# Pacing of the layer-1 table clearing on the sync engine during the layer-0 edge phase

A Trainium2 kernel in raw Bass, reviewed for correctness before it was run.

## The reference

~~~python
import numpy as np
import jax
import jax.numpy as jnp
def _softmax(x, axis=-1):
    return jax.nn.softmax(x, axis=axis)
def _gelu(x):
    return jax.nn.gelu(x, approximate=True)
def _silu(x):
    return jax.nn.silu(x)
def _sigmoid(x):
    return jax.nn.sigmoid(x)
def _layernorm(x, axis=-1, eps=1e-05):
    m = jnp.mean(x, axis=axis, keepdims=True)
    v = jnp.var(x, axis=axis, keepdims=True)
    return (x - m) / jnp.sqrt(v + eps)
def _scatter_add(tgt, idx, src, axis=0):
    return tgt.at[idx].add(src)
def _segment_sum(src, seg, n):
    return jax.ops.segment_sum(src, seg, n)
kernel_name = 'mk_gnn_resnorm_d2_gnn_r32_3a46ba'
def setup_inputs(seed: int=0):
    np.random.seed(seed)
    _w = jnp.asarray
    def _rec_inputs():
        import jax
        import jax.numpy as jnp
        _gk = jax.random.key(seed)
        x = -0.000202 + 1 * jax.random.normal(jax.random.fold_in(_gk, 1), (50000, 160), jnp.float32)
        src = jax.random.randint(jax.random.fold_in(_gk, 2), (25000,), 0, 50000, jnp.int32)
        dst = jax.random.randint(jax.random.fold_in(_gk, 3), (25000,), 0, 50000, jnp.int32)
        _o = jnp.argsort(dst, stable=True)
        src = src[_o]
        dst = dst[_o]
        edge_attr_16 = -0.000191324 + 0.999809 * jax.random.normal(jax.random.fold_in(_gk, 12), (25000, 16), jnp.float32)
        edge_attr_4 = 0.0012443 + 1.0001 * jax.random.normal(jax.random.fold_in(_gk, 13), (25000, 4), jnp.float32)
        edge_attr_64 = 0.000127647 + 1.00004 * jax.random.normal(jax.random.fold_in(_gk, 14), (25000, 64), jnp.float32)
        node_vec1 = jax.random.uniform(jax.random.fold_in(_gk, 15), (50000, 1), jnp.float32, 0.0, 1)
        return (x, src, dst, edge_attr_16, edge_attr_4, edge_attr_64, node_vec1)
    x, src, dst, edge_attr_16, edge_attr_4, edge_attr_64, node_vec1 = _rec_inputs()
    def _L0_gnn_setup():
        import jax, jax.numpy as jnp
        import numpy as np
        N, E = (1250, 20000)
        S_IN, V_IN = (64, 32)
        S_MID, V_MID = (96, 128)
        S_OUT, V_OUT = (96, 32)
        R = 64
        FC_HID = 64
        W_NUMEL = 64 + 64 + 32 + 32 + 32
        NUM_NEIGHBORS = 16.0
        def _inv(d):
            return 1.0 / jnp.sqrt(jnp.float32(d))
        def _forward(node_features, node_attr, edge_attr, edge_scalars, lin1_ws, lin1_wv, fc_w1, fc_w2, sc_ws, sc_wv, lin2_ws, lin2_wv, edge_src, edge_dst):
            n = node_features.shape[0]
            s = node_features[:, :S_IN]
            v = node_features[:, S_IN:].reshape(n, V_IN, 3)
            a = node_attr
            sc_s = s @ sc_ws * a * _inv(S_IN)
            sc_v = jnp.einsum('nci,cd->ndi', v, sc_wv) * a[:, :, None] * _inv(V_IN)
            h_s = s @ lin1_ws * a * _inv(S_IN)
            h_v = jnp.einsum('nci,cd->ndi', v, lin1_wv) * a[:, :, None] * _inv(V_IN)
            hid = jax.nn.silu(edge_scalars @ fc_w1 * _inv(R))
            w = hid @ fc_w2 * _inv(FC_HID)
            w1, w2, w3, w4, w5 = jnp.split(w, [64, 128, 160, 192], axis=-1)
            es = h_s[edge_src]
            ev = h_v[edge_src]
            e0 = edge_attr[:, :1]
            e1 = edge_attr[:, 1:4]
            m_s1 = w1 * es * e0
            m_s2 = w4 * jnp.einsum('eci,ei->ec', ev, e1) * _inv(3)
            m_v1 = (w2 * es)[:, :, None] * e1[:, None, :]
            m_v2 = w3[:, :, None] * ev * e0[:, :, None]
            m_v3 = w5[:, :, None] * jnp.cross(ev, e1[:, None, :]) * _inv(2)
            mid_s = jnp.concatenate([m_s1, m_s2], axis=-1)
            mid_v = jnp.concatenate([m_v1, m_v2, m_v3], axis=1)
            inv_nn = 1.0 / jnp.sqrt(jnp.float32(NUM_NEIGHBORS))
            agg_s = jax.ops.segment_sum(mid_s, edge_dst, num_segments=n) * inv_nn
            agg_v = jax.ops.segment_sum(mid_v, edge_dst, num_segments=n) * inv_nn
            o_s = agg_s @ lin2_ws * a * _inv(S_MID)
            o_v = jnp.einsum('nci,cd->ndi', agg_v, lin2_wv) * a[:, :, None] * _inv(V_MID)
            pre_s = sc_s + o_s
            pre_v = sc_v + o_v
            scalars = jax.nn.silu(pre_s[:, :64])
            gates = jax.nn.sigmoid(pre_s[:, 64:96])
            gated = gates[:, :, None] * pre_v
            return jnp.concatenate([scalars, gated.reshape(n, 3 * V_OUT)], axis=-1)
        key = jax.random.key(seed)
        ks = jax.random.split(key, 13)
        return {'node_features': jax.random.normal(ks[0], (N, S_IN + 3 * V_IN), jnp.float32), 'node_attr': jnp.ones((N, 1), jnp.float32), 'edge_src': jax.random.randint(ks[1], (E,), 0, N), 'edge_dst': jax.random.randint(ks[2], (E,), 0, N), 'edge_attr': jax.random.normal(ks[3], (E, 4), jnp.float32), 'edge_scalars': jax.random.normal(ks[4], (E, R), jnp.float32), 'lin1_ws': jax.random.normal(ks[5], (S_IN, S_IN), jnp.float32), 'lin1_wv': jax.random.normal(ks[6], (V_IN, V_IN), jnp.float32), 'fc_w1': jax.random.normal(ks[7], (R, FC_HID), jnp.float32), 'fc_w2': jax.random.normal(ks[8], (FC_HID, W_NUMEL), jnp.float32), 'sc_ws': jax.random.normal(ks[9], (S_IN, S_OUT), jnp.float32), 'sc_wv': jax.random.normal(ks[10], (V_IN, V_OUT), jnp.float32), 'lin2_ws': jax.random.normal(ks[11], (S_MID, S_OUT), jnp.float32), 'lin2_wv': jax.random.normal(ks[12], (V_MID, V_OUT), jnp.float32)}
    _L0_gnn_all = _L0_gnn_setup()
    _L0_gnn_in = {k: v for k, v in _L0_gnn_all.items() if k in ('lin1_ws', 'lin1_wv', 'fc_w1', 'fc_w2', 'sc_ws', 'sc_wv', 'lin2_ws', 'lin2_wv')}
    del _L0_gnn_all
    def _L1_gnn_setup():
        import jax, jax.numpy as jnp
        import numpy as np
        N = 625
        E = 10000
        MUL0 = 64
        MUL1 = 32
        FC_IN = 16
        FC_H = 64
        WNUM = 192
        key = jax.random.key(seed)
        ks = jax.random.split(key, 16)
        return {'x': jax.random.normal(ks[0], (N, MUL0 + 3 * MUL1), jnp.float32), 'node_attr': jnp.ones((N, 1), jnp.float32), 'edge_scalars': jax.random.normal(ks[1], (E, FC_IN), jnp.float32), 'edge_attr_sh': jax.random.normal(ks[2], (E, 4), jnp.float32), 'edge_src': jax.random.randint(ks[3], (E,), 0, N), 'edge_dst': jax.random.randint(ks[4], (E,), 0, N), 'Wfc1': jax.random.normal(ks[5], (FC_IN, FC_H), jnp.float32), 'Wfc2': jax.random.normal(ks[6], (FC_H, WNUM), jnp.float32), 'Wsc0': jax.random.normal(ks[7], (MUL0, MUL0), jnp.float32), 'Wsc1': jax.random.normal(ks[8], (MUL1, MUL1), jnp.float32), 'Wl1_0': jax.random.normal(ks[9], (MUL0, MUL0), jnp.float32), 'Wl1_1': jax.random.normal(ks[10], (MUL1, MUL1), jnp.float32), 'Wl2_s': jax.random.normal(ks[11], (MUL0 + MUL1, MUL0), jnp.float32), 'Wl2_v': jax.random.normal(ks[12], (MUL0 + MUL1, MUL1), jnp.float32), 'Wa': 0.1 * jax.random.normal(ks[13], (MUL0 + MUL1, 1), jnp.float32)}
    _L1_gnn_all = _L1_gnn_setup()
    _L1_gnn_in = {k: v for k, v in _L1_gnn_all.items() if k in ('Wfc1', 'Wfc2', 'Wsc0', 'Wsc1', 'Wl1_0', 'Wl1_1', 'Wl2_s', 'Wl2_v', 'Wa')}
    del _L1_gnn_all
    return {'x': x, 'src': src, 'dst': dst, 'edge_attr_16': edge_attr_16, 'edge_attr_4': edge_attr_4, 'edge_attr_64': edge_attr_64, 'node_vec1': node_vec1, 'L0_gnn_lin1_ws': _L0_gnn_in['lin1_ws'], 'L0_gnn_lin1_wv': _L0_gnn_in['lin1_wv'], 'L0_gnn_fc_w1': _L0_gnn_in['fc_w1'], 'L0_gnn_fc_w2': _L0_gnn_in['fc_w2'], 'L0_gnn_sc_ws': _L0_gnn_in['sc_ws'], 'L0_gnn_sc_wv': _L0_gnn_in['sc_wv'], 'L0_gnn_lin2_ws': _L0_gnn_in['lin2_ws'], 'L0_gnn_lin2_wv': _L0_gnn_in['lin2_wv'], 'L1_gnn_Wfc1': _L1_gnn_in['Wfc1'], 'L1_gnn_Wfc2': _L1_gnn_in['Wfc2'], 'L1_gnn_Wsc0': _L1_gnn_in['Wsc0'], 'L1_gnn_Wsc1': _L1_gnn_in['Wsc1'], 'L1_gnn_Wl1_0': _L1_gnn_in['Wl1_0'], 'L1_gnn_Wl1_1': _L1_gnn_in['Wl1_1'], 'L1_gnn_Wl2_s': _L1_gnn_in['Wl2_s'], 'L1_gnn_Wl2_v': _L1_gnn_in['Wl2_v'], 'L1_gnn_Wa': _L1_gnn_in['Wa']}
def reference(x, src, dst, edge_attr_16, edge_attr_4, edge_attr_64, node_vec1, L0_gnn_lin1_ws, L0_gnn_lin1_wv, L0_gnn_fc_w1, L0_gnn_fc_w2, L0_gnn_sc_ws, L0_gnn_sc_wv, L0_gnn_lin2_ws, L0_gnn_lin2_wv, L1_gnn_Wfc1, L1_gnn_Wfc2, L1_gnn_Wsc0, L1_gnn_Wsc1, L1_gnn_Wl1_0, L1_gnn_Wl1_1, L1_gnn_Wl2_s, L1_gnn_Wl2_v, L1_gnn_Wa):
    import jax
    import jax.numpy as jnp
    def _L0_gnn_ref(node_features, node_attr, edge_src, edge_dst, edge_attr, edge_scalars, lin1_ws, lin1_wv, fc_w1, fc_w2, sc_ws, sc_wv, lin2_ws, lin2_wv):
        import jax, jax.numpy as jnp
        import numpy as np
        N, E = (1250, 20000)
        S_IN, V_IN = (64, 32)
        S_MID, V_MID = (96, 128)
        S_OUT, V_OUT = (96, 32)
        R = 64
        FC_HID = 64
        W_NUMEL = 64 + 64 + 32 + 32 + 32
        NUM_NEIGHBORS = 16.0
        def _inv(d):
            return 1.0 / jnp.sqrt(jnp.float32(d))
        def _forward(node_features, node_attr, edge_attr, edge_scalars, lin1_ws, lin1_wv, fc_w1, fc_w2, sc_ws, sc_wv, lin2_ws, lin2_wv, edge_src, edge_dst):
            n = node_features.shape[0]
            s = node_features[:, :S_IN]
            v = node_features[:, S_IN:].reshape(n, V_IN, 3)
            a = node_attr
            sc_s = s @ sc_ws * a * _inv(S_IN)
            sc_v = jnp.einsum('nci,cd->ndi', v, sc_wv) * a[:, :, None] * _inv(V_IN)
            h_s = s @ lin1_ws * a * _inv(S_IN)
            h_v = jnp.einsum('nci,cd->ndi', v, lin1_wv) * a[:, :, None] * _inv(V_IN)
            hid = jax.nn.silu(edge_scalars @ fc_w1 * _inv(R))
            w = hid @ fc_w2 * _inv(FC_HID)
            w1, w2, w3, w4, w5 = jnp.split(w, [64, 128, 160, 192], axis=-1)
            es = h_s[edge_src]
            ev = h_v[edge_src]
            e0 = edge_attr[:, :1]
            e1 = edge_attr[:, 1:4]
            m_s1 = w1 * es * e0
            m_s2 = w4 * jnp.einsum('eci,ei->ec', ev, e1) * _inv(3)
            m_v1 = (w2 * es)[:, :, None] * e1[:, None, :]
            m_v2 = w3[:, :, None] * ev * e0[:, :, None]
            m_v3 = w5[:, :, None] * jnp.cross(ev, e1[:, None, :]) * _inv(2)
            mid_s = jnp.concatenate([m_s1, m_s2], axis=-1)
            mid_v = jnp.concatenate([m_v1, m_v2, m_v3], axis=1)
            inv_nn = 1.0 / jnp.sqrt(jnp.float32(NUM_NEIGHBORS))
            agg_s = jax.ops.segment_sum(mid_s, edge_dst, num_segments=n) * inv_nn
            agg_v = jax.ops.segment_sum(mid_v, edge_dst, num_segments=n) * inv_nn
            o_s = agg_s @ lin2_ws * a * _inv(S_MID)
            o_v = jnp.einsum('nci,cd->ndi', agg_v, lin2_wv) * a[:, :, None] * _inv(V_MID)
            pre_s = sc_s + o_s
            pre_v = sc_v + o_v
            scalars = jax.nn.silu(pre_s[:, :64])
            gates = jax.nn.sigmoid(pre_s[:, 64:96])
            gated = gates[:, :, None] * pre_v
            return jnp.concatenate([scalars, gated.reshape(n, 3 * V_OUT)], axis=-1)
        return _forward(node_features, node_attr, edge_attr, edge_scalars, lin1_ws, lin1_wv, fc_w1, fc_w2, sc_ws, sc_wv, lin2_ws, lin2_wv, edge_src, edge_dst)
    def _L1_gnn_ref(x, node_attr, edge_scalars, edge_attr_sh, edge_src, edge_dst, Wfc1, Wfc2, Wsc0, Wsc1, Wl1_0, Wl1_1, Wl2_s, Wl2_v, Wa):
        import jax, jax.numpy as jnp
        import numpy as np
        N = 625
        E = 10000
        MUL0 = 64
        MUL1 = 32
        FC_IN = 16
        FC_H = 64
        WNUM = 192
        n = x.shape[0]
        x0 = x[:, :MUL0]
        x1 = x[:, MUL0:].reshape(n, MUL1, 3)
        a = node_attr
        h = jax.nn.silu(edge_scalars @ (Wfc1 / jnp.sqrt(jnp.float32(FC_IN))))
        w = h @ (Wfc2 / jnp.sqrt(jnp.float32(FC_H)))
        w0 = w[:, :64]
        w1 = w[:, 64:128]
        w2 = w[:, 128:160]
        w3 = w[:, 160:192]
        inv8 = 1.0 / jnp.sqrt(jnp.float32(MUL0))
        inv32 = 1.0 / jnp.sqrt(jnp.float32(MUL1))
        sc = jnp.concatenate([x0 @ Wsc0 * a * inv8, (jnp.einsum('num,uv->nvm', x1, Wsc1) * a[..., None] * inv32).reshape(n, 3 * MUL1)], axis=1)
        f0 = x0 @ Wl1_0 * a * inv8
        f1 = jnp.einsum('num,uv->nvm', x1, Wl1_1) * a[..., None] * inv32
        e0 = f0[edge_src]
        e1 = f1[edge_src]
        sh0 = edge_attr_sh[:, :1]
        sh1 = edge_attr_sh[:, 1:4]
        mid0 = w0 * e0 * sh0
        mid1 = w3 * jnp.einsum('eum,em->eu', e1, sh1) / jnp.sqrt(3.0)
        mid2 = w1[:, :, None] * e0[:, :, None] * sh1[:, None, :]
        mid3 = w2[:, :, None] * e1 * sh0[:, :, None]
        cnt = jnp.clip(jax.ops.segment_sum(jnp.ones(edge_dst.shape, x.dtype), edge_dst, num_segments=n), 1.0)
        def smean(v):
            s = jax.ops.segment_sum(v, edge_dst, num_segments=n)
            return s / cnt.reshape((n,) + (1,) * (v.ndim - 1))
        n0, n1 = (smean(mid0), smean(mid1))
        n2, n3 = (smean(mid2), smean(mid3))
        scal = jnp.concatenate([n0, n1], axis=1)
        vec = jnp.concatenate([n2, n3], axis=1)
        inv96 = 1.0 / jnp.sqrt(jnp.float32(MUL0 + MUL1))
        alpha = scal @ Wa * a * inv96
        out_s = scal @ Wl2_s * a * inv96
        out_v = jnp.einsum('num,uv->nvm', vec, Wl2_v) * a[..., None] * inv96
        conv = jnp.concatenate([out_s, out_v.reshape(n, 3 * MUL1)], axis=1)
        return sc + alpha * conv
    x = _layernorm(x + _L0_gnn_ref(x, node_vec1, src, dst, edge_attr_4, edge_attr_64, L0_gnn_lin1_ws, L0_gnn_lin1_wv, L0_gnn_fc_w1, L0_gnn_fc_w2, L0_gnn_sc_ws, L0_gnn_sc_wv, L0_gnn_lin2_ws, L0_gnn_lin2_wv), axis=-1)
    x = _layernorm(x + _L1_gnn_ref(x, node_vec1, edge_attr_16, edge_attr_4, src, dst, L1_gnn_Wfc1, L1_gnn_Wfc2, L1_gnn_Wsc0, L1_gnn_Wsc1, L1_gnn_Wl1_0, L1_gnn_Wl1_1, L1_gnn_Wl2_s, L1_gnn_Wl2_v, L1_gnn_Wa), axis=-1)
    return x
_drawn_inputs = setup_inputs
def setup_inputs(seed=0):
    import zlib
    import numpy as np
    out = dict(_drawn_inputs(seed))
    spreads = {}
    factors = {'edge_attr_16': 8.0,
     'edge_attr_4': 3.036,
     'edge_attr_64': 3.385,
     'L0_gnn_lin1_ws': 4.077,
     'L0_gnn_lin1_wv': 4.765,
     'L0_gnn_fc_w1': 3.394,
     'L0_gnn_fc_w2': 3.194,
     'L0_gnn_lin2_ws': 4.682,
     'L0_gnn_lin2_wv': 4.319,
     'L1_gnn_Wfc1': 8.0,
     'L1_gnn_Wfc2': 8.0,
     'L1_gnn_Wl1_0': 8.0,
     'L1_gnn_Wl1_1': 8.0,
     'L1_gnn_Wl2_s': 8.0,
     'L1_gnn_Wl2_v': 8.0,
     'L1_gnn_Wa': 8.0}
    for name, (base, spread) in spreads.items():
        noise = np.random.default_rng([zlib.crc32(name.encode()), seed]).standard_normal(out[name].shape)
        drawn = base * np.exp(spread * noise) if base else spread * noise
        out[name] = jnp.asarray(drawn.astype(out[name].dtype))
    for name, factor in factors.items():
        out[name] = (out[name] * factor).astype(out[name].dtype)
    return out
~~~

## The kernel before

This version passed the check below.

Parts that the change does not touch are left out, as marked.

~~~python
import math
import numpy as np
import concourse.bass as bass
from concourse import mybir
from contextlib import ExitStack
F32 = mybir.dt.float32
I32 = mybir.dt.int32
ALU = mybir.AluOpType
ACT = mybir.ActivationFunctionType
P = 128
N, E = 50000, 25000
S, V = 64, 32
D = S + 3 * V
M = S + 2 * V
PAIR = 2 * P
NP = -(-E // PAIR)
T = 4
GROUP = T * P
NG = -(-N // GROUP)
N_PAD = NG * GROUP
ROWS = N_PAD + PAIR
H = 64
EPS = 1e-5
WARM = [6, 6]
LAYERS = [
# ... lines 26 to 28 left out
PACK = [("fc1_0", 2 * H), ("fc1_1", 2 * H), ("fc2_0", 224), ("fc2_1", 192),
# ... lines 30 to 36 left out
PACKED = at_
def wait_count(eng, sem, n):
    if not isinstance(n, int) or n > 0:
        eng.wait_ge(sem, n)
def run_stages(eng, base, count, depth, stages, unroll=4):
    assert (count - depth) % unroll == 0
    for k in range(base, base + depth):
        for lag, f in stages:
            if k - lag >= base:
                f(k - lag, k - lag - base, (k - lag) % unroll)
    with eng.Fori(base + depth, base + count - unroll + 1, unroll) as i:
        for r in range(unroll):
            for lag, f in stages:
                f(i + (r - lag), i + (r - lag - base), (base + depth + r - lag) % unroll)
    for k in range(base + count, base + count + depth):
        for lag, f in stages:
            if k - lag < base + count:
                f(k - lag, k - lag - base, (k - lag) % unroll)
def landed(j, turn, ring, per=16):
    return (j - turn) * (per // ring) + per
def stored(n, turn, per=16):
    return per * len(range(turn, n, 4))
RING = 8
def program(nc, A, out):
    ctx = ExitStack()
    with ctx:
        def sb(name, shape, dt=F32):
            return ctx.enter_context(nc.sbuf_tensor(name, shape, dt))
# ... lines 65 to 68 left out
        def edge2(name, shape, dt=F32):
            return [sb(f"{name}{u}", shape, dt) for u in range(2)] * (RING // 2)
        def edge4(name, shape, dt=F32):
            return [sb(f"{name}{u}", shape, dt) for u in range(4)] * (RING // 4)
        def sem(name):
            return ctx.enter_context(nc.semaphore(name))
        def sem4(name):
            return [sem(f"{name}{u}") for u in range(4)]
        def dram(name, shape):
            return nc.dram_tensor(name, shape, F32, kind="Internal").ap()
        x1_rows = dram("x1_rows", (N_PAD, D))
        table = [dram(f"table{l}", (ROWS, LAYERS[l]["ROW"])) for l in range(2)]
        ident = sb("ident", [P, P])
        weights = sb("weights", [P, PACKED])
        def packed(name, rows=P):
            return weights[0:rows, PLACE[name]]
        fc1 = [packed("fc1_0"), packed("fc1_1", 32)]
        fc2 = [packed(f"fc2_{l}") for l in range(2)]
        lin1_m = [packed(f"lin1_m{l}") for l in range(2)]
        lin1_z = [packed(f"lin1_z{l}", 2 * V) for l in range(2)]
        mapA = [packed(f"mapA{l}") for l in range(2)]
        mapB = [packed(f"mapB{l}") for l in range(2)]
        mapC = packed("mapC", 3 * V)
        self_m = [packed(f"self_m{l}") for l in range(2)]
        self_z = [packed(f"self_z{l}") for l in range(2)]
        zeros = sb("zeros", [P, 16 * 192])
        earlier = sb("earlier", [P, PAIR])
        spare_row = sb("spare_row", [P, NP, 2])
        spare_i = sb("spare_i", [P, NP, 2], I32)
        minus_half = sb("minus_half", [P, T])
        quarter = sb("quarter", [P, T])
        dst_all = sb("dst_all", [P, NP * 2], I32)
        attr_all = sb("attr_all", [P, NP * 2, 6])
        ea_all = sb("ea_all", [P, NP * 2, 6])
        row_all = sb("row_all", [P, NP * 2], I32)
        dst_f = sb("dst_f", [P, NP * 2])
        to_spare = sb("to_spare", [P, NP * 2])
        a_all = sb("a_all", [P, NG, T])
        src_all = sb("src_all", [P, NP * 2], I32)
        xg = [sb(f"xg{u}", [P, 2, D + 1]) for u in range(RING)]
        attrT = edge4("attrT", [P, P])
        dst_row = edge4("dst_row", [P, PAIR], I32)
        xgT = edge2("xgT", [P, 3, P])
        xz = edge2("xz", [P, 2, V])
        hidT = edge2("hidT", [P, P])
        hs = edge2("hs", [P, 2, D + 2 * V])
        mid = edge2("mid", [P, 2, 352])
        midT = edge2("midT", [P, 6, P])
        msg = [edge2(f"msg{l}_", [P, 2, LAYERS[l]["ROW"]]) for l in range(2)]
        pe1 = edge2("pe1", [P, 2, 3 * V])
        same0 = edge4("same0", [P, P])
        same1 = edge4("same1", [P, PAIR])
        sums = edge4("sums", [P, 2, 192])
        prod = edge2("prod", [P, 2, 3 * V])
        crossA = edge2("crossA", [P, 2, 3 * V])
        crossB = edge2("crossB", [P, 2, 3 * V])
        dot = edge2("dot", [P, 2, V])
        is_later = edge2("is_later", [P, 2])
        step = edge2("step", [P, 2])
        junk = sb("junk", [P, 3 * P])
        xT = four("xT", [M, GROUP])
        zT = four("zT", [T * V, P])
        x1g = four("x1g", [P, T, D])
        x1z = two("x1z", [P, T, V])
        tab = four("tab", [P, T, 192])
        gate = two("gate", [P, T, 96])
        res = four("res", [P, T, D])
        stats = two("stats", [P, T, 6])
        mean2, apart, squares, apart2, var_in, var_e, neg_mean = [
            sb(n, [P, T]) for n in ("mean2", "apart", "squares", "apart2", "var_in", "var_e", "neg_mean")]
        rstd = four("rstd", [P, T])
        shift = four("shift", [P, T])
        y = four("y", [P, T, D])
        small = two("small", [P, T, 4])
        W1 = LAYERS[1]["ROW"]
        tab1 = [t_[:, :, :].rearrange("p t c -> p (t c)")[:, 0:T * W1].rearrange("p (t c) -> p t c", c=W1) for t_ in tab]
        ps = ctx.enter_context(nc.psum_tensor("ps", [P, 8 * 512], F32))
        def bank(b, n=512):
            return ps[:, b * 512:b * 512 + n]
        xgT_ps = bank(0, 384).rearrange("p (k e) -> p k e", k=3)
        hidT_ps = bank(1)[:, 384:512]
        h_ps = bank(1, 2 * D).rearrange("p (t c) -> p t c", t=2)
        w_ps = [ps[:, 1024:2048].rearrange("p (t c) -> p t c", t=2)[:, :, 0:L["W"]] for L in LAYERS]
        midT_ps = bank(4, 768).rearrange("p (k e) -> p k e", k=6)
        o_ps = [bank(6, 2 * (L["SO"] + 128)).rearrange("p (t c) -> p t c", t=2) for L in LAYERS]
        sum_ps = [bank(7, 2 * L["ROW"]).rearrange("p (t c) -> p t c", t=2) for L in LAYERS]
        n0_ps = [ps[:, u * 1024:(u + 1) * 1024].rearrange("p (b c) -> p b c", b=2)[:, :, 0:384]
                 .rearrange("p b (t c) -> p b t c", t=2) for u in range(2)]
        x0_ps = [bank(4 + 2 * u).rearrange("p (t c) -> p t c", t=T) for u in range(2)]
        z0_ps = [bank(5 + 2 * u, T * V).rearrange("p (t c) -> p t c", t=T) for u in range(2)]
        x1T_ps = [bank(2 * u) for u in range(2)]
        z1T_ps = [bank(2 * u + 1, P) for u in range(2)]
        n1_ps = [ps[:, (2 + u) * 1024:(3 + u) * 1024].rearrange("p (b c) -> p b c", b=2)[:, :, 0:2 * D]
                 .rearrange("p b (t c) -> p b t c", t=2) for u in range(2)]
        n0_ps, x0_ps, z0_ps, x1T_ps, z1T_ps, n1_ps = [b * 2 for b in (n0_ps, x0_ps, z0_ps, x1T_ps, z1T_ps, n1_ps)]
        s_w = sem("weights_loaded")
        s_all = sem("edge_arrays_loaded")
        s_fill = sem("weights_cleared")
        s_scaled = sem("weights_scaled")
        s_pconst = sem("pool_constants_made")
        s_step = sem("constants_step")
        s_zero = [sem(f"table{l}_zeroed") for l in range(2)]
        s_src = sem("src_loaded")
        s_attr = sem4("attr_loaded") * 2
        s_drow = sem4("dst_row_loaded") * 2
        s_gather = [sem(f"rows_gathered{u}") for u in range(RING)]
        s_scat = sem4("sums_scattered")
        s_sptick = sem("sp_waited")
        s_atick = sem("act_waited")
        s_dtick = sem("dve_waited")
        s_xz = sem("z_gathered_together")
        s_xgT = sem("xg_turned")
        s_xgTsb = sem("xg_turned_copied")
        s_hid = sem("hidden_done")
        s_hidsb = sem("hidden_copied")
        s_h = sem("h_done")
        s_hs = sem("h_copied")
        s_wd = sem("edge_weights_done")
        s_ea = sem("edge_attr_scaled")
        s_prod = sem("dot_products_ready")
        s_dot1 = sem("dot_first_sum")
        s_dot2 = sem("dot_second_sum")
        s_cross = sem("cross_difference")
        s_mid = sem("products_ready")
        s_midT = sem("products_turned")
        s_midTsb = sem("products_turned_copied")
        s_o = sem("second_map_done")
        s_ms = sem("message_scalars_ready")
        s_pe1 = sem("message_vector_part")
        s_mv = sem("message_vectors_ready")
        s_dstf = sem("dst_as_float")
        s_tsp = sem("spare_distance")
        s_same = sem("same_dst_ready")
        s_later = sem("later_edges_marked")
        s_stepd = sem("step_to_spare_row")
        s_row = sem("table_rows_ready")
        s_sum = sem("pair_summed")
        s_sumsb = sem("pair_sums_copied")
        s_nxT = sem4("turned_x_loaded")
        s_nx = sem4("node_inputs_loaded")
        s_z1 = sem("self_connection_added")
        s_nT = sem("nodes_turned")
        s_nTsb = sem("nodes_turned_copied")
        s_np = sem("self_connection_done")
        s_xb = sem("x_turned_back")
        s_added = sem("table_row_added")
        s_scgate = sem("gates_scaled")
        s_gate = sem("gates_ready")
        s_f = sem("gated_ready")
        s_res = sem("residual_ready")
        s_bn = sem("stats_ready")
        s_p1, s_p2, s_p3, s_p4 = [sem(f"variance_step{n}") for n in range(4)]
        s_rstd = sem("rstd_ready")
        s_shift = sem("shift_ready")
        s_y = sem("y_ready")
        s_store = sem4("y_stored")
        s_q1 = sem("count_step1")
        s_q2 = sem("count_step2")
        s_q3 = sem("count_step3")
        s_q4 = sem("count_step4")
        s_q5 = sem("factor_ready")
        i96 = 1 / math.sqrt(96.0)
        scales = [
            (fc1[0][:, :], 1 / 8), (fc1[1][:, :], 1 / 4),
            (fc2[0][:, 0:160], 1 / 8), (fc2[0][:, 160:192], 1 / 8 / math.sqrt(3.0)),
            (fc2[0][:, 192:224], 1 / 8 / math.sqrt(2.0)),
            (fc2[1][:, 0:160], 1 / 8), (fc2[1][:, 160:192], 1 / 8 / math.sqrt(3.0)),
            (mapA[0][:, 0:96], i96 / 4), (mapA[0][:, 96:128], 1 / math.sqrt(128.0) / 4),
            (mapB[0][:, :], 1 / math.sqrt(128.0) / 4), (mapC[:, :], 1 / math.sqrt(128.0) / 4),
            (mapA[1][:, :], i96), (mapB[1][:, :], i96)]
        for l in range(2):
            SG = LAYERS[l]["SG"]
            v32 = 1 / math.sqrt(32.0)
            scales += [(lin1_m[l][:, 0:S], 1 / 8), (lin1_m[l][:, S:M], v32), (lin1_z[l][:, :], v32),
                       (self_m[l][:, 0:SG], 1 / 8), (self_m[l][:, SG:SG + 2 * V], v32), (self_z[l][:, :], v32)]
        block = ctx.enter_context(nc.Block())
        @block.sync
        def _(sp):
            sp.dma_start(src_all[:, :], A["src_col"]).then_inc(s_src, 16)
            sp.dma_start(weights[:, :], A["weights"]).then_inc(s_w, 16)
            sp.dma_start(dst_all[:, :], A["dst_col"]).then_inc(s_all, 16)
            sp.dma_start(attr_all[:, :, :].rearrange("p a b -> p (a b)"), A["attr6"]).then_inc(s_all, 16)
            sp.dma_start(a_all[:, :, :].rearrange("p g t -> p (g t)"), A["a_node"]).then_inc(s_all, 16)
            for l in range(2):
                base = l * NP
                def load_attr(j, m, u):
                    wait_count(sp, s_hid, j - 3)
                    R2 = 2 * LAYERS[l]["R"]
                    sp.dma_start(attrT[u][0:R2, :], A[f"attrT{l}"][bass.ds(m, 1)].rearrange("a k e -> k (a e)")).then_inc(s_attr[u], 16)
                def load_dst_row(j, m, u):
                    wait_count(sp, s_same, j - 3)
                    sp.dma_start(dst_row[u][:, :], A["dst_row"][bass.ds(m, 1), :].partition_broadcast(P)).then_inc(s_drow[u], 16)
                def clear_table0(j, m, u):
                    if isinstance(m, int) and m == 3:
                        sp.wait_ge(s_fill, 1)
                        W0 = LAYERS[0]["ROW"]
                        for k in range(25):
                            n = min(2048, ROWS - k * 2048)
                            sp.dma_start(table[0][k * 2048:k * 2048 + n, :].rearrange("(p r) c -> p (r c)", p=P),
                                         zeros[:, 0:n // P * W0]).then_inc(s_zero[0], 16)
                def clear_table1(j, m, u):
                    sp.dma_start(table[1][bass.ds(m * GROUP, GROUP), :].rearrange("(p t) c -> p (t c)", t=T),
                                 zeros[:, 0:T * LAYERS[1]["ROW"]]).then_inc(s_zero[1], 16)
                assert NP == NG
                run_stages(sp, base, NP, 10, [(0, load_attr), (0, load_dst_row)] + [(0, clear_table0), (4, clear_table1)] * (l == 0), RING)
                W = LAYERS[l]["ROW"]
                def load_turned(g, m, u):
                    wait_count(sp, s_xb, g - 3)
                    sp.dma_start(xT[u][:, :], A["xT"][bass.ds(m, 1)].rearrange("a k n -> k (a n)")).then_inc(s_nxT[u], 16)
                    sp.dma_start(zT[u][:, :], A["zT"][bass.ds(m, 1)].rearrange("a k n -> k (a n)")).then_inc(s_nxT[u], 16)
                def load_x1(g, m, u):
                    wait_count(sp, s_z1, g - 3 - NG)
                    sp.sem_inc(s_sptick, 1)
                    sp.dma_start(x1g[u][:, :, :].rearrange("p t c -> p (t c)"),
                                 x1_rows[bass.ds(m * GROUP, GROUP), :].rearrange("(p t) c -> p (t c)", t=T)).then_inc(s_nxT[u], 32)
                def load_table(g, m, u):
                    if isinstance(m, int) and m == 0:
                        for v in range(4):
                            sp.wait_ge(s_scat[v], stored((l + 1) * NP, v, 32))
                    wait_count(sp, s_res, g - 3)
                    sp.sem_inc(s_sptick, 1)
                    sp.dma_start(tab[u][:, :, :].rearrange("p t c -> p (t c)")[:, 0:T * W],
                                 table[l][bass.ds(m * GROUP, GROUP), :].rearrange("(p t) c -> p (t c)", t=T)).then_inc(s_nx[u], 16)
                if l == 0:
                    run_stages(sp, 0, NG, 10, [(0, load_turned), (2, load_table)])
                    sp.dma_start(table[1][N_PAD:ROWS, :].rearrange("(p t) c -> p (t c)", p=P),
                                 zeros[:, 0:2 * LAYERS[1]["ROW"]]).then_inc(s_zero[1], 16)
                else:
                    for u in range(4):
                        sp.wait_ge(s_store[u], stored(NG, u))
                    run_stages(sp, NG, NG, 10, [(0, load_x1), (2, load_table)])
            for u in range(4):
                sp.wait_ge(s_store[u], stored(2 * NG, u))
        @block.gpsimd
        def _(pool):
            nc.gpsimd.memset(ident[:, :], 0.0)
            nc.gpsimd.memset(earlier[:, :], 1.0)
            nc.gpsimd.memset(minus_half[:, :], -0.5)
            nc.gpsimd.memset(quarter[:, :], 0.25)
            nc.gpsimd.iota(spare_i[:, :, :], pattern=[[0, NP], [P, 2]], base=N_PAD, channel_multiplier=1).then_inc(s_step, 1)
            pool.wait_ge(s_step, 1)
            nc.gpsimd.affine_select(out=ident[:, :], in_=ident[:, :], compare_op=ALU.not_equal, fill=1.0,
                                    base=0, pattern=[[-1, P]], channel_multiplier=1)
            nc.gpsimd.affine_select(out=earlier[:, P:PAIR], in_=earlier[:, P:PAIR], compare_op=ALU.is_gt, fill=0.0,
                                    base=0, pattern=[[-1, P]], channel_multiplier=1)
            nc.gpsimd.tensor_copy(spare_row[:, :, :], spare_i[:, :, :]).then_inc(s_pconst, 1)
            for l in range(2):
                rows, width = (A["x_rows"], D + 1) if l == 0 else (x1_rows, D)
                def gather(j):
                    wait_count(pool, s_xgT, j - RING + 1)
                    if l == 0:
                        wait_count(pool, s_ea, j - RING + 1)
                    for t in range(2):
                        at = (j - l * NP) * 2 + t
                        pool.indirect_dma_start(
                            out=xg[j % RING][:, t, 0:width], out_offset=None, in_=rows,
                            in_offset=bass.IndirectOffsetOnAxis(ap=src_all[:, at:at + 1], axis=0)).then_inc(s_gather[j % RING], 16)
                def scatter(j):
                    pool.wait_ge(s_sumsb, j + 1)
                    if l == 0:
                        pool.wait_ge(s_row, j + 1)
                    if j > 0:
                        pool.wait_ge(s_scat[(j - 1) % 4], landed(j - 1, (j - 1) % 4, 4, 32))
                    if j == l * NP:
                        pool.wait_ge(s_zero[l], 16 * (25 if l == 0 else NG + 1))
                    W = LAYERS[l]["ROW"]
                    for t in range(2):
                        at = (j - l * NP) * 2 + t
                        pool.indirect_dma_start(
                            out=table[l], out_offset=bass.IndirectOffsetOnAxis(ap=row_all[:, at:at + 1], axis=0),
                            in_=sums[j % 4][:, t, 0:W], in_offset=None, compute_op=ALU.add).then_inc(s_scat[j % 4], 16)
                if l == 0:
                    pool.wait_ge(s_src, 16)
                else:
                    for u in range(4):
                        pool.wait_ge(s_store[u], stored(NG, u))
                for k in range(l * NP, (l + 1) * NP + RING):
                    if k < (l + 1) * NP:
                        gather(k)
                    if k - RING >= l * NP:
                        scatter(k - RING)
                def powers(g, m, u):
                    st = stats[u]
                    tt, ts = nc.gpsimd.tensor_tensor, nc.gpsimd.tensor_scalar
                    pool.wait_ge(s_bn, g + 1)
                    wait_count(pool, s_y, g - 3)
                    tt(mean2[:, :], st[:, :, 1], st[:, :, 4], ALU.add)
                    tt(apart[:, :], st[:, :, 1], st[:, :, 4], ALU.subtract)
                    tt(squares[:, :], st[:, :, 2], st[:, :, 5], ALU.add).then_inc(s_p1, 1)
                    pool.wait_ge(s_p1, g + 1)
                    tt(apart2[:, :], apart[:, :], apart[:, :], ALU.mult)
                    ts(neg_mean[:, :], mean2[:, :], -0.5, None, ALU.mult)
                    ts(var_in[:, :], squares[:, :], 1.0 / D, EPS, ALU.mult, ALU.add).then_inc(s_p2, 1)
                    pool.wait_ge(s_p2, g + 1)
                    tt(apart2[:, :], apart2[:, :], quarter[:, :], ALU.mult).then_inc(s_p3, 1)
                    pool.wait_ge(s_p3, g + 1)
                    tt(var_e[:, :], var_in[:, :], apart2[:, :], ALU.add).then_inc(s_p4, 1)
                    pool.wait_ge(s_p4, g + 1)
                    tt(rstd[u][:, :], var_e[:, :], minus_half[:, :], ALU.pow).then_inc(s_rstd, 1)
                    pool.wait_ge(s_rstd, g + 1)
                    tt(shift[u][:, :], neg_mean[:, :], rstd[u][:, :], ALU.mult).then_inc(s_shift, 1)
                def factor(g, m, u):
                    tt = nc.gpsimd.tensor_tensor
                    tb, q = tab1[u], small[u]
                    pool.wait_ge(s_q2, g + 1 - NG)
                    a_of = a_all[:, bass.ds(m, 1), :].rearrange("p g t -> p (g t)")
                    tt(q[:, :, 1], a_of, q[:, :, 1], ALU.mult).then_inc(s_q3, 1)
                    pool.wait_ge(s_q3, g + 1 - NG)
                    tt(q[:, :, 2], q[:, :, 1], tb[:, :, 0], ALU.mult).then_inc(s_q4, 1)
                    pool.wait_ge(s_q4, g + 1 - NG)
                    tt(q[:, :, 3], q[:, :, 2], q[:, :, 1], ALU.mult).then_inc(s_q5, 1)
                def scale_gates(g, m, u):
                    pool.wait_ge(s_gate, g + 1)
                    a = a_all[:, bass.ds(m, 1), :].rearrange("p g t -> p (g t)").unsqueeze(2).to_broadcast([P, T, 96])
                    nc.gpsimd.tensor_tensor(gate[u][:, :, :], gate[u][:, :, :], a, ALU.mult).then_inc(s_scgate, 1)
                if l == 0:
                    run_stages(pool, 0, NG, 10, [(0, scale_gates), (3, powers)])
                else:
                    run_stages(pool, NG, NG, 6, [(0, factor), (1, powers)])
        @block.tensor
        def _(pe):
            mm, turn = nc.tensor.matmul, nc.tensor.transpose
            pe.wait_ge(s_scaled, 1)
            pe.wait_ge(s_pconst, 1)
            for l in range(2):
                L = LAYERS[l]
                SO, R2 = L["SO"], 2 * L["R"]
                def turn_x(j, m, u):
                    pe.wait_ge(s_gather[u], landed(j, u, RING, 32))
                    pe.wait_ge(s_xz, j + 1)
                    wait_count(pe, s_xgTsb, j)
                    for t in range(2):
                        turn(xgT_ps[:, t, :], xg[u][:, t, 0:M], ident[:, :])
                    turn(xgT_ps[0:2 * V, 2, :], xz[u][:, :, :], ident[:, :]).then_inc(s_xgT, 1)
                def hidden(j, m, u):
                    pe.wait_ge(s_attr[u], landed(j, u % 4, 4))
                    wait_count(pe, s_hidsb, j)
                    mm(hidT_ps, fc1[l][0:R2, :], attrT[u][0:R2, :], start=True, stop=True).then_inc(s_hid, 1)
                def first_map(j, m, u):
                    pe.wait_ge(s_xgTsb, j + 1)
                    wait_count(pe, s_hs, j)
                    pe.wait_ge(s_hidsb, j + 1)
                    for t in range(2):
                        mm(h_ps[:, t, 0:M], xgT[u][:, t, :], lin1_m[l][:, :], start=True, stop=True)
                    mm(h_ps[:, :, M:D], xgT[u][0:2 * V, 2, :], lin1_z[l][:, :], start=True, stop=True).then_inc(s_h, 1)
                def edge_weights(j, m, u):
                    wait_count(pe, s_mid, j)
                    for t in range(2):
                        q = slice(t * H, (t + 1) * H)
                        last = mm(w_ps[l][:, t, :], hidT[u][q, :], fc2[l][q, :], start=True, stop=True)
                    last.then_inc(s_wd, 1)
                def turn_mid(j, m, u):
                    pe.wait_ge(s_mid, j + 1)
                    wait_count(pe, s_midTsb, j)
                    for c in range(2):
                        for t in range(2):
                            last = turn(midT_ps[:, 2 * c + t, :], mid[u][:, t, c * P:(c + 1) * P], ident[:, :])
                    if L["cross"]:
                        for t in range(2):
                            last = turn(midT_ps[0:96, 4 + t, :], mid[u][:, t, 256:352], ident[:, :])
                    last.then_inc(s_midT, 1)
                def second_map(j, m, u):
                    pe.wait_ge(s_midTsb, j + 1)
                    wait_count(pe, s_ms, j)
                    wait_count(pe, s_mv, j)
                    for t in range(2):
                        mm(o_ps[l][:, t, 0:SO + V], midT[u][:, t, :], mapA[l][:, :], start=t == 0, stop=not L["cross"],
                           skip_group_check=True)
                        last = mm(o_ps[l][:, t, SO + V:SO + 4 * V], midT[u][:, 2 + t, :], mapB[l][:, :], start=False,
                                  stop=not L["cross"], skip_group_check=True)
                        if L["cross"]:
                            last = mm(o_ps[l][:, t, SO:SO + 3 * V], midT[u][0:96, 4 + t, :], mapC[:, :], start=False,
                                      stop=True, skip_group_check=True)
                    last.then_inc(s_o, 1)
                def sum_pair(j, m, u):
                    pe.wait_ge(s_ms, j + 1)
                    pe.wait_ge(s_mv, j + 1)
                    pe.wait_ge(s_same, j + 1)
                    wait_count(pe, s_sumsb, j)
                    mm(sum_ps[l][:, 0, :], same0[u][:, :], msg[l][u][:, 0, :], start=True, stop=False)
                    mm(sum_ps[l][:, 0, :], same1[u][:, 0:P], msg[l][u][:, 1, :], start=False, stop=True)
                    mm(sum_ps[l][:, 1, :], same1[u][:, P:PAIR], msg[l][u][:, 1, :], start=True, stop=True).then_inc(s_sum, 1)
                if l == 1:
                    pe.wait_ge(s_res, NG)
                run_stages(pe, l * NP, NP, 10, [(1, first_map), (0, hidden), (1, edge_weights), (0, turn_x),
                                                (3, second_map), (2, turn_mid), (5, sum_pair)], RING)
                def self_connection(o, z, u, w_m, w_z):
                    for t in range(T):
                        mm(o[:, t // 2, t % 2, 0:z], xT[u][:, t * P:(t + 1) * P], w_m[:, :], start=True, stop=True)
                    for b in range(2):
                        last = mm(o[:, b, :, z:z + V], zT[u][:, :], w_z[:, b * 2 * V:(b + 1) * 2 * V], start=True, stop=True)
                    last.then_inc(s_np, 1)
                def nodes0(g, m, u):
                    pe.wait_ge(s_nxT[u], landed(g, u, 4, 32))
                    wait_count(pe, s_added, g - 1)
                    self_connection(n0_ps[u], 160, u, self_m[0], self_z[0])
                def turn_back(g, m, u):
                    wait_count(pe, s_res, g - 1)
                    for t in range(T):
                        turn(x0_ps[u][:, t, :], xT[u][:, t * P:(t + 1) * P], ident[:, :])
                    turn(z0_ps[u].rearrange("p t c -> p (t c)"), zT[u][:, :], ident[:, :]).then_inc(s_xb, 1)
                def turn1(g, m, u):
                    pe.wait_ge(s_nxT[u], landed(g, u, 4, 32))
                    pe.wait_ge(s_xz, g + 1 + 2 * NP - NG)
                    wait_count(pe, s_nTsb, g - 1 - NG)
# ... lines 474 to 483 left out
                if l == 0:
                    run_stages(pe, 0, NG, 6, [(0, nodes0), (1, turn_back)])
                else:
                    run_stages(pe, NG, NG, 6, [(0, turn1), (1, nodes1)])
        @block.scalar
        def _(act):
            copy = nc.scalar.copy
            for l in range(2):
                L = LAYERS[l]
                SO, W = L["SO"], L["ROW"]
                def copy_h(j, m, u):
                    act.wait_ge(s_h, j + 1)
                    if not (isinstance(j, int) and j == (l + 1) * NP - 1):
                        act.wait_ge(s_hid, j + 2)
                    wait_count(act, s_mid, j - 1)
# ... lines 499 to 504 left out
                def copy_z(j, m, u):
                    act.wait_ge(s_gather[u], landed(j, u, RING, 32))
                    wait_count(act, s_xgT, j - 1)
                    copy(xz[u][:, :, :], xg[u][:, :, M:D]).then_inc(s_xz, 1)
# ... lines 509 to 524 left out
                def copy_sums(j, m, u):
                    act.wait_ge(s_sum, j + 1)
                    wait_count(act, s_scat[u % 4], landed(j - 4, u % 4, 4, 32))
                    copy(sums[u][:, :, 0:W], sum_ps[l][:, :, :]).then_inc(s_sumsb, 1)
                run_stages(act, l * NP, NP, 10, [(0, copy_z), (1, copy_h), (0, hidden_act), (0, copy_xT),
                                                 (3, copy_message), (2, copy_midT), (5, copy_sums)], RING)
                def gates(g, m, u):
                    act.wait_ge(s_added, g + 1)
# ... lines 533 to 537 left out
                def copy_z1(g, m, u):
                    act.wait_ge(s_nxT[u], landed(g, u, 4, 32))
                    wait_count(act, s_nT, g - 1 - NG)
                    copy(x1z[u][:, :, :], x1g[u][:, :, M:D]).then_inc(s_xz, 1)
# ... lines 542 to 546 left out
                def normalise(g, m, u):
                    act.wait_ge(s_shift, g + 1)
                    wait_count(act, s_store[u], landed(g - 4, u, 4))
                    for t in range(T):
                        last = nc.scalar.activation(y[u][:, t, :], res[u][:, t, :], ACT.Identity,
                                                    scale=rstd[u][:, t:t + 1], bias=shift[u][:, t:t + 1])
                    last.then_inc(s_y, 1)
                def store(g, m, u):
# ... lines 555 to 557 left out
                    act.dma_start(to[bass.ds(m * GROUP, GROUP), :].rearrange("(p t) c -> p (t c)", t=T),
                                  y[u][:, :, :].rearrange("p t c -> p (t c)")).then_inc(s_store[u], 16)
                run_stages(act, l * NG, NG, 10, ([(0, gates)] if l == 0 else [(0, copy_z1), (1, copy_nT)]) + [(5, store), (4, normalise)])
        @block.vector
        def _(dve):
# ... lines 563 to 578 left out
            for l in range(2):
                L = LAYERS[l]
                SO = L["SO"]
                def scale_attr(j, m, u):
                    dve.wait_ge(s_gather[u], landed(j, u, RING, 32))
                    at = bass.ds(m * 2, 2)
                    a = xg[u][:, :, D:D + 1].to_broadcast([P, 2, 6])
# ... lines 586 to 631 left out
                def compare(j, m, u):
                    dve.wait_ge(s_drow[u], landed(j, u % 4, 4))
                    wait_count(dve, s_sum, j - 3)
                    def dst(t):
# ... lines 636 to 653 left out
                if l == 0:
                    run_stages(dve, 0, NP, 10, [
                        (4, message_vectors), (0, scale_attr), (2, compare), (4, message_sum), (2, mark_later),
                        (1, products), (2, step_rows), (3, choose_rows)], RING)
                else:
                    run_stages(dve, NP, NP, 10, [
                        (4, message_vectors), (2, compare), (4, message_sum), (1, products)], RING)
                def add_table(g, m, u):
                    dve.wait_ge(s_np, g + 1)
                    dve.wait_ge(s_nx[u], landed(g, u, 4))
                    t4 = tab[u][:, :, :].rearrange("p (b t) c -> p b t c", b=2)
                    tt(t4, n0_ps[u], t4, ALU.add).then_inc(s_added, 1)
# ... lines 666 to 676 left out
                def residual1(g, m, u):
                    tb, q = tab1[u], small[u]
                    dve.wait_ge(s_nx[u], landed(g, u, 4))
                    wait_count(dve, s_res, g - 1)
                    nc.vector.tensor_scalar(q[:, :, 0], tb[:, :, 161], 1.0, None, ALU.max).then_inc(s_q1, 1)
# ... lines 682 to 704 left out
                if l == 0:
                    run_stages(dve, 0, NG, 6, [(2, gated0), (0, add_table), (2, residual0), (3, stats_of)])
                else:
                    run_stages(dve, NG, NG, 6, [(0, residual1), (1, stats_of), (0, table_row1)])
def weights_of(g):
    w = np.zeros((P, PACKED), np.float32)
# ... lines 711 to 713 left out
    for l, (w1, w2, l1s, l1v, scs, scv) in enumerate([
            ("L0_gnn_fc_w1", "L0_gnn_fc_w2", "L0_gnn_lin1_ws", "L0_gnn_lin1_wv", "L0_gnn_sc_ws", "L0_gnn_sc_wv"),
            ("L1_gnn_Wfc1", "L1_gnn_Wfc2", "L1_gnn_Wl1_0", "L1_gnn_Wl1_1", "L1_gnn_Wsc0", "L1_gnn_Wsc1")]):
        R, SG, SO = LAYERS[l]["R"], LAYERS[l]["SG"], LAYERS[l]["SO"]
# ... lines 718 to 738 left out
def kernel(**inputs):
# ... lines 740 to 769 left out
    aps = {k[3:]: nc.dram_tensor(k, v.shape, mybir.dt.from_np(v.dtype), kind="ExternalInput").ap()
           for k, v in arrays.items()}
    out = nc.dram_tensor("out_rows", (N_PAD, D), F32, kind="ExternalOutput").ap()
# ... lines 773 to 777 left out
~~~

## The change

The zero-fill of `table[1]` is spread over the layer-0 edge phase instead of running ahead of the other engines. Each chunk now lags the row loads by eight pairs and waits for progress of the scatter-add of the same pair, so that the clears share DMA time evenly with the gathers and scatters. The last eight chunks skip the wait, so that the tail of the phase does not hold back the node loads.

~~~diff
--- before.py
+++ after.py
@@ -266,12 +266,14 @@
                             n = min(2048, ROWS - k * 2048)
                             sp.dma_start(table[0][k * 2048:k * 2048 + n, :].rearrange("(p r) c -> p (r c)", p=P),
                                          zeros[:, 0:n // P * W0]).then_inc(s_zero[0], 16)
                 def clear_table1(j, m, u):
+                    if not (isinstance(m, int) and m >= NP - 8):
+                        sp.wait_ge(s_scat[u % 4], landed(j, u % 4, 4, 32) - 16)
                     sp.dma_start(table[1][bass.ds(m * GROUP, GROUP), :].rearrange("(p t) c -> p (t c)", t=T),
                                  zeros[:, 0:T * LAYERS[1]["ROW"]]).then_inc(s_zero[1], 16)
                 assert NP == NG
-                run_stages(sp, base, NP, 10, [(0, load_attr), (0, load_dst_row)] + [(0, clear_table0), (4, clear_table1)] * (l == 0), RING)
+                run_stages(sp, base, NP, 10, [(0, load_attr), (0, load_dst_row)] + [(0, clear_table0), (8, clear_table1)] * (l == 0), RING)
                 W = LAYERS[l]["ROW"]
                 def load_turned(g, m, u):
                     wait_count(sp, s_xb, g - 3)
                     sp.dma_start(xT[u][:, :], A["xT"][bass.ds(m, 1)].rearrange("a k n -> k (a n)")).then_inc(s_nxT[u], 16)
~~~

## The check

The check is the build for the chip, then a run in the instruction-level simulator with its race detector on. The run must end, and the outputs must be finite and agree with the reference within bounds. The ways it can end:

A. it passes
B. a data race: two accesses to the same memory (SBUF, PSUM or DRAM) that nothing orders, a PSUM bank conflict among them
C. a semaphore race: a wait that different increments can meet, or an increment or clear that is not ordered with a wait and can change what the wait sees
D. deadlock or hang: instructions wait on each other for ever, whether the build finds the cycle, the simulator stops, or the run times out
E. NaN or inf turns up in an output or on the way
F. wrong values: finite, but they differ from the reference by more than the check allows
G. a read of memory that was never written or still holds another tile's data, or an access out of bounds
H. the build refuses the kernel: no space, an operand or instruction that the hardware rules do not allow, or a check of the builder such as low-precision accumulation
I. the chip stops the program with an error

## The review, before the run

**Trip counts.** `NP` and `NG` are both 98. With depth 10 and unroll 8, the prologue runs `clear_table1` for j = 0, 1. The loop has i = 10, 18, …, 90 and covers j = 2..89. The epilogue covers j = 90..97. Lag 8 fits depth 10, so all 98 chunks are still issued. The guard `m >= NP - 8` skips the wait for exactly j = 90..97, where `m` is a Python int. In the loop, u = (2 + r) % 8 and j = 2 + r + 8n, so `u % 4` equals j % 4 and the right semaphore is chosen.

**Deadlock.** At step k the sync engine has already issued `load_attr(k)` and `load_dst_row(k)`, and then it waits on scatter k-8.
- That scatter needs `sum_pair(k-8)`, which sits at PE step k-3, and `copy_sums(k-8)` at ACT step k-3. `choose_rows(k-8)` sits at DVE step k-5.
- All of these need loads no later than k-3, and gathers that Pool issues before `scatter(k-8)`.
- `scatter(0)` needs the 25 clears of `table[0]`, which are issued at step 3, before the first new wait at step 8.
- No cycle appears.

**Data ordering on `table[1]`.** The first layer-1 scatter waits for `s_zero[1]` at 16 * (NG + 1) = 1584. That is 98 chunks plus the tail rows, and it is unchanged. `zeros` is still read only after `sp.wait_ge(s_fill, 1)` at step 3. The new wait adds order and removes none. Addresses, shapes and values are unchanged, so no wrong value, NaN or unwritten read follows.

**The count on `s_scat`.** This is the place that deserves the least trust. `scatter(j)` issues two indirect DMAs, t = 0 and t = 1, and each does `.then_inc(s_scat[j % 4], 16)`. Nothing waits between the two. Pool only waits for the previous pair, with `landed(j - 1, (j - 1) % 4, 4, 32)`. A pair therefore adds 32 from two DMAs that are in flight together.

- For j = 0, `landed(0, 0, 4, 32) - 16` is 16. For j = 4 it is 48, and for j = 89 (turn 1) it is 88 * 8 + 32 - 16 = 720.
- Each target lies halfway through a pair. It can be met by the t = 0 DMA, by the t = 1 DMA, or by some engines' increments from each.
- The DMA page of the Trainium skill says that a DMA's semaphore counts up to 16 engines finishing independently. It also says that two DMAs in flight on one semaphore can fill each other's count, and that sharing a queue does not order completions.

Every other visible wait on a shared DMA semaphore uses a full count. `copy_sums` and Pool use multiples of 32 on `s_scat`. `load_table` uses `stored(..., 32)`, the node loads use `landed(g, u, 4, 32)`, and the `s_zero` waits use the whole total. The rings of four and eight semaphores for loads issued on one queue serve the same rule. The new wait is the only one that stops inside a group of unordered increments.

There is a second weakness. The sync wait for pair j comes at step j+8, while `scatter(j+4)` increments the same semaphore; it needs loads up to step j+9, but for j = 89 the loads end at step 97, ahead of the wait in that step. For j = 89 those later increments are not ordered after the wait. They are ordered after pair j's full 32 through Pool's chain, so this alone would be tolerable with a full count.

No data depends on which of the two DMAs satisfied the wait, since it only paces the clear. The results would be right. However, a detector that judges semaphores would object regardless of what memory the wait protects.

**Build.** The wait value is the same kind of affine loop expression as other waits, minus a constant. There is no new memory or operand, and PSUM is untouched.

The main route to a pass is a detector that treats the two Pool DMAs as completing in issue order.

Chances: A 22%, B 3%, C 68%, D 4%, E 0.5%, F 1%, G 0.5%, H 0.5%, I 0.5%.

Forecast: C.

## The result

The version failed with a semaphore race.

~~~text
SemaphoreRace: SP (I-112) waits for semaphore $125 sums_scattered0 >= 16, which can be met by Pool (I-911) (incremented it to 16) and also by Pool (I-914) (incremented it to 32): on hardware the wait may pass after either.
~~~

## The repair

A later version passed the same check. Against the failing version:

~~~diff
--- before.py
+++ after.py
@@ -262,19 +262,19 @@
                     if isinstance(m, int) and m == 3:
                         sp.wait_ge(s_fill, 1)
                         W0 = LAYERS[0]["ROW"]
                         for k in range(25):
                             n = min(2048, ROWS - k * 2048)
                             sp.dma_start(table[0][k * 2048:k * 2048 + n, :].rearrange("(p r) c -> p (r c)", p=P),
                                          zeros[:, 0:n // P * W0]).then_inc(s_zero[0], 16)
                 def clear_table1(j, m, u):
                     if not (isinstance(m, int) and m >= NP - 8):
-                        sp.wait_ge(s_scat[u % 4], landed(j, u % 4, 4, 32) - 16)
+                        sp.wait_ge(s_scat[u % 4], landed(j, u % 4, 4, 32))
                     sp.dma_start(table[1][bass.ds(m * GROUP, GROUP), :].rearrange("(p t) c -> p (t c)", t=T),
                                  zeros[:, 0:T * LAYERS[1]["ROW"]]).then_inc(s_zero[1], 16)
                 assert NP == NG
                 run_stages(sp, base, NP, 10, [(0, load_attr), (0, load_dst_row)] + [(0, clear_table0), (8, clear_table1)] * (l == 0), RING)
                 W = LAYERS[l]["ROW"]
                 def load_turned(g, m, u):
                     wait_count(sp, s_xb, g - 3)
                     sp.dma_start(xT[u][:, :], A["xT"][bass.ds(m, 1)].rearrange("a k n -> k (a n)")).then_inc(s_nxT[u], 16)
                     sp.dma_start(zT[u][:, :], A["zT"][bass.ds(m, 1)].rearrange("a k n -> k (a n)")).then_inc(s_nxT[u], 16)
~~~

## Why

**The fault.** The cause is the wait value in `clear_table1`: `sp.wait_ge(s_scat[u % 4], landed(j, u % 4, 4, 32) - 16)`. The semaphore it reads is raised in `scatter(j)`, where the loop `for t in range(2)` issues two indirect DMAs. Each ends in `.then_inc(s_scat[j % 4], 16)`, and Pool waits for nothing between the two. A pair therefore adds 32 from two transfers that can be in flight together, and the subtracted 16 puts the target halfway through the pair.

**How the message arises.** For j = 0 the target is (0 - 0) * (32 // 4) + 32 - 16 = 16 on `s_scat[0]`, which is `sums_scattered0`. For j = 4 it is already 48, and the later wait in `load_table` on that semaphore is for 800. So the SP wait for 16 is the one for chunk 0.

The first two increments of `s_scat[0]` come from the t = 0 and t = 1 DMAs of `scatter(0)`. The next come from `scatter(4)`, whose DMAs Pool issues only after full-count waits on pairs 0 to 3. The increments to 16 and to 32 in the message are therefore the two DMAs of pair 0. Either may land first on hardware, so either may release the wait, and the checker says so: "on hardware the wait may pass after either."

**The repair.** The only changed line drops `- 16`. The target for chunk 0 becomes 32, which needs both DMAs in whichever order they land. For every guarded j the target is the total after pair j.

`scatter(j+4)` cannot raise the semaphore early. Pool holds every scatter after the first behind `pool.wait_ge(s_scat[(j - 1) % 4], landed(j - 1, (j - 1) % 4, 4, 32))`, so pair j is complete before pair j+4 is issued. The wait now has one definite meaning: pair j has landed. This cures the ambiguity; it does not merely hide it.

**What is not the cause.** The lag of 8 in `(8, clear_table1)` and the guard `m >= NP - 8` are the same in the failing and the passing version. So are the two increments per pair on one semaphore. Waiting for the second DMA as well adds no cycle: Pool already waits for the full pair before its next scatter, and the repaired run ended.

**Memory.** The wait protects no bytes. Layer-0 scatters write `table[0]`, while the clear reads `zeros` and writes `table[1]`. The first layer-1 scatter is held by the full count 16 * (NG + 1) on `s_zero[1]`, a line that did not change.

**Not settled.** The message reports only one wait. By the same arithmetic each guarded chunk, j = 0 to 89, has a half-pair target, but no run shows the others reported. The evidence does not show the failing version's output values, or whether the pacing makes the kernel faster.

## On a chip

By the code, little harm would follow: passing after either DMA only moves the clear of `table[1]` a little earlier, and `s_zero[1]` still holds back the first scatter that needs it. The ambiguity itself is real on hardware, because the Trainium skill's page "DMA: Bandwidth & Descriptors" says that engines finish independently and that two DMAs in flight on one semaphore can fill each other's count. No chip run is shown.

## The review in hindsight

The forecast was right, and so was the cause. The deciding step was setting the target against its sources: "For j = 0, `landed(0, 0, 4, 32) - 16` is 16", next to a scatter that issues two DMAs of 16 with nothing waiting between them. The message names the same semaphore, the same value and the two increments to 16 and 32.

The review also kept apart whether the results would be right and whether the semaphore has one meaning. It closed the memory question through `s_zero[1]` and still forecast a failure.

Its "second weakness", the later increments by `scatter(j+4)`, was judged "tolerable with a full count". The repaired version uses exactly that full count and passed.

## What to carry to other kernels

When a wait is added on a semaphore that several DMAs raise, list the increments between one full group and the next, and check that the target falls on a group boundary. A target inside a group of transfers in flight together can be met by any of them, and the race detector refused it here even though the wait only sets a pace and guards no data. Also check that the next group cannot start before this one is complete; here Pool's own full-count wait ensures it.
